# A change to a kernel

A Trainium2 kernel in raw Bass. Each change is traced through the code before it is run; then its result is given, and at the end why.

## The inputs

From the reference program:

~~~python
kernel_name = 'mk_sandwich_d4_jaxref_r8_ea86f2'
~~~

The reference program's inputs, by name, type and shape:

~~~text
L0_attn_x: float32 [8, 512, 128]
L0_attn_wq_w: float32 [128, 128]
L0_attn_wq_b: float32 [128]
L0_attn_wk_w: float32 [128, 128]
L0_attn_wk_b: float32 [128]
L0_attn_wv_w: float32 [128, 128]
L0_attn_wv_b: float32 [128]
L0_attn_wo_w: float32 [128, 128]
L0_attn_wo_b: float32 [128]
L0_attn_qn_w: float32 [8]
L0_attn_kn_w: float32 [8]
L0_ffn_w1_w: float32 [512, 128]
L0_ffn_w1_s: float32 [512]
L0_ffn_w2_w: float32 [512, 128]
L0_ffn_w2_s: float32 [512]
L0_ffn_h1_w: float32 [512, 512]
L0_ffn_h1_s: float32 [512]
L0_ffn_h2_w: float32 [512, 512]
L0_ffn_h2_s: float32 [512]
L0_ffn_w3_w: float32 [128, 512]
L0_ffn_w3_s: float32 [128]
L1_attn_W_qkv: float32 [384, 128]
L1_attn_b_qkv: float32 [384]
L1_ffn_norm_scale: float32 [128]
L1_ffn_gate_w: float32 [32, 128]
L1_ffn_gate_b: float32 [32]
L1_ffn_w1: float32 [32, 256, 128]
L1_ffn_b1: float32 [32, 256]
L1_ffn_w2: float32 [32, 128, 128]
L1_ffn_b2: float32 [32, 128]
L2_attn_norm_in_w: float32 [128]
L2_attn_conv_w: float32 [128, 1, 4]
L2_attn_conv_b: float32 [128]
L2_attn_q_w: float32 [128, 1024]
L2_attn_k_w: float32 [128, 1024]
L2_attn_v_w: float32 [128, 1024]
L2_attn_out_w: float32 [1024, 128]
L2_attn_alpha_w: float32 [128, 1024]
L2_attn_alpha_b: float32 [1024]
L2_attn_beta_w: float32 [128, 16]
L2_attn_beta_b: float32 [16]
L2_attn_head_norm_w: float32 [16, 64]
L2_attn_u1_w: float32 [128, 64]
L2_attn_u1_b: float32 [64]
L2_attn_u2_w: float32 [64, 128]
L2_attn_u2_b: float32 [128]
L2_attn_ff_norm_w: float32 [128]
L2_attn_ff_w1: float32 [128, 512]
L2_attn_ff_w3: float32 [128, 512]
L2_attn_ff_w2: float32 [512, 128]
L2_ffn_ln_w: float32 [128]
L2_ffn_Wg: float32 [128, 8]
L2_ffn_bg: float32 [8]
L2_ffn_W1a: float32 [8, 128, 512]
L2_ffn_b1a: float32 [8, 512]
L2_ffn_W1b: float32 [8, 128, 512]
L2_ffn_b1b: float32 [8, 512]
L2_ffn_W2: float32 [8, 512, 128]
L2_ffn_b2: float32 [8, 128]
L3_attn_Wq: float32 [128, 128]
L3_attn_bq: float32 [128]
L3_attn_Wdown: float32 [128, 32]
L3_attn_bdown: float32 [32]
L3_attn_Wup: float32 [32, 256]
L3_attn_bup: float32 [256]
L3_attn_Wout: float32 [128, 128]
L3_attn_bout: float32 [128]
L3_ffn_Wg: float32 [128, 8]
L3_ffn_gamma: float32 [8, 128]
L3_ffn_beta: float32 [8, 128]
L3_ffn_W1: float32 [8, 128, 512]
L3_ffn_b1: float32 [8, 512]
L3_ffn_W2: float32 [8, 512, 128]
L3_ffn_b2: float32 [8, 128]
~~~

## The kernel

This version passes the check below. Parts that the changes do not touch are left out, as marked.

~~~python
from contextlib import ExitStack
import numpy as np
import concourse.bass as bass
from concourse import mybir
F32 = mybir.dt.float32
I32 = mybir.dt.int32
ALU = mybir.AluOpType
ACT = mybir.ActivationFunctionType
AX = mybir.AxisListType
STAGES = (0, 1, 2, 3, 4, 5, 6, 7)
B, L, D = 8, 512, 128
P = 128
# ... lines 13 to 26 left out
class Core:
    def __init__(self, nc, ctx, A):
        self.nc, self.A = nc, A
        sb = lambda n, s: ctx.enter_context(nc.sbuf_tensor(n, s, F32))
        self.x = sb("x", [P, NT + TB, D])
        self.xn = sb("xn", [P, NT, D])
        self.xT = sb("xT", [P, (B + 1) * L])
        self.ident = sb("ident", [P, P])
        self.beta = sb("beta", [P, B, NT, 2])
        self.mhalf = sb("mhalf", [P, 64])
        self.sems = {}
# ... lines 38 to 43 stand in the diff
    def lasting_sem(self, name):
        if name not in self.sems:
            self.sems[name] = self.ctx.enter_context(self.nc.semaphore(name))
        return self.sems[name]
# ... lines 48 to 51 left out
class Stage:
# ... lines 53 to 56 left out
        core.stage_ctx, core.stage_tag, core.tokens = self.ctx, tag, {}
    def sb(self, name, shape, dt=F32):
        return self.ctx.enter_context(self.c.nc.sbuf_tensor(f"{self.tag}_{name}", shape, dt))
    def load(self, name, shape, group=0):
        t = self.sb(name, shape)
        self.loads.append((t, self.c.A[f"{self.tag}_{name}"], group))
        self.due[group] = self.c.load_counts[group] = self.c.load_counts.get(group, 0) + 16
        return t
    def issue_loads(self, sp):
        for t, src, group in self.loads:
            sp.dma_start(t[:], src).then_inc(self.c.lasting_sem(f"loaded{group}"), 16)
    def wait_loads(self, eng, group=0):
        eng.wait_ge(self.c.lasting_sem(f"loaded{group}"), self.due[group])
# ... lines 70 to 72 left out
    def __init__(self, st, name, eps, rms=False):
        self.st, self.eps, self.rms = st, eps, rms
# ... lines 75 to 108 left out
class Pre:
    def __init__(self, st, inner=None, eps=0.0, gamma=None, both=False, static=False):
        self.st, self.inner, self.gamma, self.both = st, inner, gamma, both
# ... lines 112 to 179 left out
    def pe(self, pe, b):
# ... lines 181 to 184 left out
        for n, src in enumerate(srcs):
# ... lines 186 to 190 left out
            if n == len(srcs) - 1:
                pe.drain().then_inc(self.y_free, 1)
    def act(self, a, b):
# ... lines 194 to 202 left out
        if self.both:
            a.drain().then_inc(self.t_free, 1)
            a.wait_ge(self.t_ready, 1)
            a.sem_clear(self.t_ready)
        a.activation(c.xT[:, bass.ds(b * L, L)], c.ps[7][:], ACT.Identity, scale=scale).then_inc(self.xT_ready, 1)
        a.drain().then_inc(self.t_free, 1)
class Post:
    def __init__(self, st):
        self.st = st
# ... lines 212 to 224 left out
def stage_ffn0(core):
    st = Stage(core, "f0")
# ... lines 227 to 243 left out
    with nc.Block() as block:
        @block.sync
        def _(sp):
            st.issue_loads(sp)
            sp.wait_ge(core.lasting_sem("zeros_ready"), 1)
            for xs, n in zip(core.xs, ROWS):
                for r in range(0, n, P * NT):
                    m = min(P * NT, n - r)
                    sp.dma_start(xs[r:r + m, :].rearrange("(p t) d -> p t d", p=P),
                                 core.xn[:, 0:m // P, :]).then_inc(core.lasting_sem("zeroed"), 16)
        @block.gpsimd
        def _(g):
            ch = Chain(g, core.lasting_sem("pool_chain"))
# ... lines 257 to 265 left out
        def _(pe):
# ... lines 267 to 281 left out
            with pe.Fori(0, B) as b:
                for m in range(1, HC):
                    up(m, c.xT[:, bass.ds(b * L, L)])
                for n, w in enumerate((h1, h2)):
# ... lines 286 to 295 left out
                    pe.drain().then_inc(h_free[n], 1)
# ... lines 297 to 310 left out
                pe.drain().then_inc(h_free[2], 1)
# ... lines 312 to 321 left out
        def _(a):
# ... lines 323 to 326 left out
            def silu(m):
# ... lines 328 to 333 left out
                a.drain().then_inc(free[i], 1)
            pre.act(a, 0)
            silu(0)
            with a.Fori(0, B) as b:
                for m in range(1, HC):
                    silu(m)
                for n, sc in enumerate((g1, g2)):
                    a.wait_ge(h_free[n + 1], 1)
                    a.sem_clear(h_free[n + 1])
                    for m in range(HC):
# ... lines 344 to 347 left out
                        a.drain().then_inc(free[m], 1)
# ... lines 349 to 359 left out
        def _(v):
            ch = Chain(v, core.lasting_sem("dve_chain"))
# ... lines 362 to 368 left out
            def gated(m):
# ... lines 370 to 376 left out
                d = v.drain()
# ... lines 378 to 421 left out
        self.sb = [-(-((n * L * topk + E * (blk - 1)) // blk) // self.BPS) for n in batches]
# ... lines 423 to 460 left out
def stage_routed(core, tag, inner, eps, residual, kind):
    st = Stage(core, tag)
    c, nc = core, core.nc
    s = lambda name: core.lasting_sem(f"{tag}_{name}")
    pl = PLANS[tag]
    E, K, FC, BLK, BPS, SB, G, RING, WR = pl.E, pl.topk, pl.FC, pl.blk, pl.BPS, pl.SB, pl.G, pl.ring, pl.wring
# ... lines 467 to 498 left out
        nb, c1 = st.sb("bias", [P, WR, BPS, 2]), st.sb("c1", [P, 1])
# ... lines 500 to 512 left out
    T_, Y_, R_, C_ = 4, 5, 6, 7
    xs = [c.xs[g][0:pl.sb[g] * L, :] for g in range(G)]
    os = [nc.dram_tensor(f"{tag}_rows_out{g}", (pl.sb[g] * L, D), F32, kind="Internal").ap() for g in range(G)]
# ... lines 516 to 541 left out
    with nc.Block() as block:
        @block.sync
        def _(sp):
            st.issue_loads(sp)
            def weights(k):
                g = pl.group(k)
                q = (k - pl.k0[g]) * BPS
                sp.wait_ge(map_ready, g + 1)
                if k >= WR:
                    sp.wait_ge(d_ps, (k - WR + 1) * FC)
                e = nc.values_load_multi_w_load_instructions(bmap[g][0:1, q:q + BPS], engines=(mybir.EngineType.SP,),
                                                             min_val=0, max_val=E - 1)[1]
                for j in range(BPS):
                    sp.dma_start(w[:, k % WR * BPS + j, :],
                                 c.A[f"{tag}_w"][bass.ds(e[j], 1), :, :].rearrange("o p n -> p (o n)")).then_inc(w_in[k % WR], 16)
            def rows_in(k):
                g = pl.group(k)
                r = (k - pl.k0[g]) * L
                sp.wait_ge(scattered[g], 16 * tiles[g] * K)
                if k >= RING:
                    sp.wait_ge(x_ps, k - RING + 1)
                sp.dma_start(xg[:, k % RING], xs[g][r:r + L, :].rearrange("(p t) d -> p t d", p=P)).then_inc(x_in[k % RING], 16)
# ... lines 564 to 573 left out
        def _(g):
            ch = Chain(g, core.lasting_sem("pool_chain"))
# ... lines 576 to 582 left out
            def gather(i, j, tile):
                n = j * TB + tile
                for k in range(K):
                    g.indirect_dma_start(out=back[:, n, k, :], out_offset=None, in_=os[i],
                                         in_offset=bass.IndirectOffsetOnAxis(ap=idx[i][:, n, k:k + 1], axis=0)).then_inc(got[j], 16)
# ... lines 588 to 745 left out
        def _(a):
            def turned(b, early=False):
# ... lines 748 to 751 left out
                a.activation(xTs[:, b % 2, :], c.ps[bank], ACT.Identity, scale=1.0 if relu else gamma[:, 0:1]).then_inc(xT_ready, 1)
# ... lines 753 to 778 left out
            def front(u):
                k, m, i = u // FC, u % FC, u % DEPTH
                a.wait_ge(a_ps, u + 1)
                if relu:
                    if u >= DEPTH:
                        a.wait_ge(d_ps, u - DEPTH + 1)
                    for j in range(BPS):
                        r = a.activation(h[:, i, cols(j)], c.ps[u % 4][:, cols(j)], ACT.Relu,
                                         bias=w[:, k % WR * BPS + j, pl.BA + m:pl.BA + m + 1])
# ... lines 788 to 792 left out
                if silu:
                    for j in range(BPS):
                        r = a.activation(ta[:, i, cols(j)], c.ps[bank][:, cols(j)], ACT.Silu,
                                         bias=w[:, k % WR * BPS + j, pl.BA + m:pl.BA + m + 1])
# ... lines 797 to 804 left out
                a.drain()
                a.activation(tc[:, i, :], ta[:, i, :], ACT.Sigmoid, scale=-1.702, bias=c1[:]).then_inc(ta_ready, 1)
# ... lines 807 to 851 left out
        def _(v):
            ch = Chain(v, core.lasting_sem("dve_chain"))
# ... lines 854 to 998 left out
            v.wait_ge(core.lasting_sem("zeroed"), 16 * core.zeroing)
# ... lines 1000 to 1067 left out
H, HD = 16, 8
# ... lines 1069 to 1074 left out
def stage_attn0(core):
    st = Stage(core, "a0")
# ... lines 1077 to 1102 left out
    def half(h):
        return slice(h * (P // 2), (h + 1) * (P // 2))
    with nc.Block() as block:
# ... lines 1106 to 1109 left out
        def _(g):
            ch = Chain(g, core.lasting_sem("pool_chain"))
# ... lines 1112 to 1331 left out
        def _(v):
            ch = Chain(v, core.lasting_sem("dve_chain"))
# ... lines 1334 to 1433 left out
def stage_attn1(core):
    st = Stage(core, "a1")
# ... lines 1436 to 1441 left out
    xn, xT = st.sb("xn", [P, 2, TB, D]), st.sb("xT", [P, 2, L])
# ... lines 1443 to 1453 left out
    with nc.Block() as block:
# ... lines 1455 to 1458 left out
        def _(g):
            ch = Chain(g, core.lasting_sem("pool_chain"))
# ... lines 1461 to 1470 left out
        def _(pe):
# ... lines 1472 to 1478 left out
            def queries(b):
                pe.wait_ge(xT_ready, b + 1)
                pe.matmul(c.ps[3][:], wq[:], xT[:, b % 2, :], start=True, stop=True).then_inc(q_ps, 1)
            def keys(b):
                pe.matmul(c.ps[2][:], wk[:], xT[:, b % 2, :], start=True, stop=True).then_inc(k_ps, 1)
# ... lines 1484 to 1547 left out
        def _(a):
            def copy_input(b):
                a.wait_ge(xT_ps, b + 1)
                a.activation(xT[:, b % 2, :], c.ps[7][:], ACT.Copy).then_inc(xT_ready, 1)
            def queries(b):
                a.wait_ge(q_ps, b + 1)
                a.activation(q[:], c.ps[3][:], ACT.Identity, bias=bq[:]).then_inc(q_ready, 1)
            def keys(b):
                a.wait_ge(k_ps, b + 1)
                a.activation(k[:], c.ps[2][:], ACT.Identity, bias=bk[:]).then_inc(k_ready, 1)
# ... lines 1558 to 1582 left out
        def _(v):
            ch = Chain(v, core.lasting_sem("dve_chain"))
# ... lines 1585 to 1644 left out
def stage_attn3(core):
    st = Stage(core, "a3")
# ... lines 1647 to 1659 left out
    xn, xT = st.sb("xn", [P, TB, D]), st.sb("xT", [P, L])
# ... lines 1661 to 1688 left out
    with nc.Block() as block:
# ... lines 1690 to 1693 left out
        def _(g):
            ch = Chain(g, core.lasting_sem("pool_chain"))
# ... lines 1696 to 1739 left out
        def _(pe):
# ... lines 1741 to 1748 left out
            def project(b):
# ... lines 1750 to 1752 left out
                pe.matmul(c.ps[3][0:LAT, :], wd[:], xT[:], start=True, stop=True).then_inc(lat_ps, 1)
# ... lines 1754 to 1762 left out
            def score_sums(n):
# ... lines 1764 to 1771 left out
                pe.drain().then_inc(qk_read, 1)
            def value_sums(n):
# ... lines 1774 to 1782 left out
                pe.drain().then_inc(pv_read, 1)
                if t == TB - 1:
                    pe.drain().then_inc(o_ps, 1)
# ... lines 1786 to 1817 left out
        def _(a):
            st.wait_loads(a)
            def input_norm(b):
# ... lines 1821 to 1823 left out
                for t in range(TB):
                    r = a.activation(xn[:, t, :], c.x[:, b * TB + t, :], ACT.Identity, scale=rstd[:, b % 2, t:t + 1],
                                     bias=shift[:, b % 2, t:t + 1])
                r.then_inc(xn_ready, 1)
            def copy_input(b):
                a.wait_ge(x_ps, b + 1)
                a.activation(xT[:], c.ps[3][:], ACT.Copy).then_inc(xT_ready, 1)
            def copy_latent(b):
                a.wait_ge(lat_ps, b + 1)
                a.activation(lat[:], c.ps[3][0:LAT, :], ACT.Identity, bias=bd[:]).then_inc(lat_ready, 1)
# ... lines 1834 to 1870 left out
        def _(v):
            ch = Chain(v, core.lasting_sem("dve_chain"))
# ... lines 1873 to 1881 left out
            def rotate(b):
# ... lines 1883 to 1892 left out
                half = HD // 2
# ... lines 1894 to 1907 left out
            def centre(n):
# ... lines 1909 to 1913 left out
                v.drain().then_inc(s_read, 1)
# ... lines 1915 to 1975 left out
DH, NPAIR = 64, 8
CH = 64
NC = L // CH
LEVELS = 6
KCONV = 4
# ... lines 1981 to 2003 stand in the diff
        @block.sync
        def _(sp):
            st.issue_loads(sp)
        @block.gpsimd
        def _(g):
            ch = Chain(g, core.lasting_sem("pool_chain"))
# ... lines 2010 to 2017 left out
        def _(pe):
# ... lines 2019 to 2026 left out
            def betas(b):
# ... lines 2028 to 2033 left out
                for u in range(NC):
                    for h in range(2):
                        r = pe.matmul(c.psum[h * DH:(h + 1) * DH, 6 + i, u * NPAIR:(u + 1) * NPAIR],
# ... lines 2037 to 2050 stand in the diff
            a.wait_ge(hp_zero, 1)
            a.sem_clear(hp_zero)
            def conv_in(b):
                i = b % 2
                a.wait_ge(t_ready[i], 1)
                a.sem_clear(t_ready[i])
                a.activation(hp[:, i, pad:], c.ps[4 + i], ACT.Identity, scale=gamma[:]).then_inc(hp_ready[i], 1)
            def silu(b):
                i = b % 2
# ... lines 2060 to 2073 stand in the diff
            ch.reset()
            st.wait_loads(v)
            def first(b):
                n1.dve_stats(v, ch, rows_of(b))
# ... lines 2078 to 2094 left out
            def betas(b):
# ... lines 2096 to 2098 left out
                r = v.tensor_tensor(bt[:, b * NC:(b + 1) * NC, :], c.ps[6 + i][:, 0:NC * NPAIR].rearrange("p (u a) -> p u a", u=NC),
                                    bb[:].unsqueeze(1).broadcast_to((P, NC, NPAIR)), ALU.add)
# ... lines 2101 to 2118 left out
            v.drain().then_inc(b_ready, 1)
    st.ctx.close()
def stage_delta(core):
    st = Stage(core, "e")
    c, nc, s = core, core.nc, core.sem
    load = st.load
    HC = CH // 2
    low = load("low", [P, LEVELS, HC])
    lowi = st.sb("lowi", [P, LEVELS, HC], I32)
    eye = load("eye", [P, CH])
    eyei = st.sb("eyei", [P, CH], I32)
    ow = load("ow", [P, NPAIR, D])
    hnw = load("hnw", [P, NPAIR])
    ones, hm = st.sb("ones", [P, DH]), st.sb("headmask", [P, 2])
    half_power = st.sb("half_power", [P, 16])
    W, hs = st.sb("w", [P, WCOLS]), st.sb("hs", [P, L])
    sq, kn, kqn, kdn = st.sb("sq", [P, 2, L]), st.sb("kn", [P, L]), st.sb("kqn", [P, 2, L]), st.sb("kdn", [P, 2, L])
    al, be, tail, tailn = st.sb("al", [P, L]), st.sb("be", [P, L]), st.sb("tail", [P, L]), st.sb("tailn", [P, L])
    k, kd, kdH, tH = st.sb("k", [P, L]), st.sb("kd", [P, 2, L]), st.sb("kdH", [P, 2, L]), st.sb("tH", [P, TB])
    N = st.sb("N", [P, LEVELS - 1, L])
    T, TT0, TT, TTH = (st.sb(n, [P, L]) for n in ("T", "TT0", "TT", "TTH"))
    Z, ZX, TX, NA = st.sb("Z", [P, NC, HC]), st.sb("ZX", [P, TB, CH]), st.sb("TX", [P, TB, CH]), st.sb("NA", [P, TB, CH])
    AT, ATX = st.sb("AT", [P, L]), st.sb("ATX", [P, TB, 4, CH])
    ket, bvn, bv = st.sb("ket", [P, NC, DH]), st.sb("bvn", [P, NC, DH]), st.sb("bv", [P, NC, DH])
    owp = st.sb("owp", [P, D])
    S, U = st.sb("S", [P, DH]), st.sb("U", [P, 2, DH])
    y, ysq = st.sb("y", [P, L]), st.sb("ysq", [P, L])
    ssb, rk = st.sb("ssb", [P, 2, TB, 2]), st.sb("rk", [P, TB, 2])
    rq = [st.sb(f"rq{n}", [P, 2 * TB]) for n in range(3)]
    su, sums = st.sb("su", [P, TB, 2]), st.sb("sums", [P, 4 * TB])
# ... lines 2149 to 2155 stand in the diff
    d_ps, at_free, gr0_ps, gr_ps, gr_fwd, gr_free = s("diag_ps"), s("AT_free"), s("gram0_ps"), s("gram_ps"), s("gram_seen"), s("gram_free")
    n_ready, lv_ready = s("N_ready"), s("scaled_ready")
    z_ps, z_ready = [s(f"Z{h}_ps") for h in range(2)], [s(f"Z{h}_ready") for h in range(2)]
# ... lines 2159 to 2165 left out
    Z_, T_, G_, H_, O_, Q_, K_, X_ = range(8)
    LAST = B * NPAIR
    UNROLL = 13
    def half(h):
        return slice(h * DH, (h + 1) * DH)
    def chunk(u):
        return slice(u * CH, (u + 1) * CH)
# ... lines 2173 to 2178 left out
    def tails(l, of=tail):
        if l == 0:
            return al[:]
# ... lines 2182 to 2188 left out
    eyes = eye[:].unsqueeze(1).broadcast_to((P, NC, CH))
    with nc.Block() as block_:
        @block_.sync
# ... lines 2192 to 2201 stand in the diff
        def _(g):
            ch = Chain(g, core.lasting_sem("pool_chain"))
            ch.reset()
# ... lines 2205 to 2217 left out
            def hidden(i):
                g.tensor_copy(hs[:], c.xT[:, bass.ds((i % B) * L, L)]).then_inc(hs_ready, 1)
# ... lines 2220 to 2224 left out
            def gated_queries():
                g.wait_ge(al_ready, 1)
                g.sem_clear(al_ready)
                return g.tensor_tensor(kdn[:, 1, :], kqn[:, 1, :], al[:], ALU.mult)
            def gated_keys():
                g.wait_ge(kq_ready, 1)
                g.sem_clear(kq_ready)
                return g.tensor_tensor(kdn[:, 0, :], kqn[:, 0, :], al[:], ALU.mult)
# ... lines 2233 to 2256 left out
            with g.Fori(0, LAST + 1) as i:
# ... lines 2258 to 2270 left out
                g.tensor_copy(owp[:], ow[:, bass.ds(((i + LAST - 1) % LAST) // B, 1), :].rearrange("p o d -> p (o d)"))
# ... lines 2272 to 2295 left out
        def _(pe):
# ... lines 2297 to 2356 left out
            def cross_z():
                pe.wait_ge(t_ready, 1)
                pe.sem_clear(t_ready)
                for t in range(TB):
                    for h in range(2):
                        r = pe.matmul(c.psum[half(h), Z_, chunk(t)], NA[half(h), t, :], T[half(h), chunk(2 * t)], start=True, stop=True)
                r.then_inc(zx_ps, 1)
            def cross_t():
# ... lines 2365 to 2368 left out
                for t in range(TB):
                    for h in range(2):
                        r = pe.matmul(c.psum[half(h), Z_, chunk(TB + t)], ZX[half(h), t, :], TTH[half(h), chunk(2 * t + 1)],
                                      start=True, stop=True)
                r.then_inc(tx_ps, 1)
            def solve(t):
# ... lines 2375 to 2380 left out
                for h in range(2):
                    pe.matmul(c.psum[half(h), H_, P:P + DH], TTH[half(h), chunk(2 * t)], bv[half(h), 2 * t, :], start=True, stop=True)
                for h in range(2):
                    pe.matmul(c.psum[half(h), H_, P + DH:2 * P], TX[half(h), t, :], bv[half(h), 2 * t, :], start=True, stop=False)
                for h in range(2):
                    r = pe.matmul(c.psum[half(h), H_, P + DH:2 * P], TTH[half(h), chunk(2 * t + 1)], bv[half(h), 2 * t + 1, :],
                                  start=False, stop=True)
                r.then_inc(u_ps, 1)
            def state_and_output(t):
                pe.wait_ge(u_ready, 1)
                pe.sem_clear(u_ready)
                if t + 1 < TB:
                    for n in range(2):
                        for h in range(2):
                            r = pe.matmul(c.psum[half(h), H_, 2 * P:2 * P + DH], ket[half(h), 2 * t + n, :], U[half(h), n, :],
                                          start=(n == 0), stop=(n == 1))
                    r.then_inc(s_ps, 1)
                for h in range(2):
                    pe.matmul(c.psum[half(h), O_, block(t)], U[half(h), 0, :], ATX[half(h), t, 0:2, :],
                              start=(t == 0), stop=False, skip_group_check=True)
                for h in range(2):
                    r = pe.matmul(c.psum[half(h), O_, chunk(2 * t + 1)], U[half(h), 1, :], ATX[half(h), t, 2, :],
# ... lines 2403 to 2405 left out
            def from_state(t):
# ... lines 2407 to 2411 left out
                for n in range(2):
                    for h in range(2):
                        r = pe.matmul(c.psum[half(h), H_, chunk(n)], kdH[half(h), 0, chunk(2 * t + n)], S[half(h), :],
                                      start=True, stop=True)
                r.then_inc(p_ps, 1)
                for h in range(2):
                    pe.matmul(c.psum[half(h), O_, block(t)], S[half(h), :], kdH[half(h), 1, block(t)],
                              start=True, stop=False, skip_group_check=True)
            def project_q():
# ... lines 2421 to 2424 left out
                pe.matmul(c.ps[Q_][:], W[:, 0:P], hs[:], start=True, stop=True)
            def project_k():
                pe.matmul(c.ps[K_][:], W[:, P:2 * P], hs[:], start=True, stop=True).then_inc(qk_ps, 1)
            def sums_by_head(of, at, t, done):
                for bank, other in ((X_, 0), (K_, 1)):
                    for h in range(2):
                        a = 1 - h if other else h
                        r = pe.matmul(c.psum[half(a), bank, 2 * at:2 * at + 2], of[half(h), chunk(2 * t + a)], hm[half(h), :],
# ... lines 2433 to 2435 left out
            def square_sums():
                pe.wait_ge(sq_ready, 1)
                pe.sem_clear(sq_ready)
# ... lines 2439 to 2449 stand in the diff
                for h in range(2):
                    r = pe.matmul(c.psum[half(h), X_, :], ones[:], sq[:, h, :], start=True, stop=True)
                r.then_inc(rk_ps, 1)
# ... lines 2453 to 2464 stand in the diff
                    sums_by_head(ysq, t, t, sy_ps if t + 1 == TB else None)
            def output():
                pe.wait_ge(sums_read, 1)
                pe.sem_clear(sums_read)
                pe.wait_ge(bv_read, 1)
                pe.sem_clear(bv_read)
                for t in range(TB):
                    for h in range(2):
                        r = pe.matmul(c.ps[Q_ + h][:, block(t)], y[half(h), block(t)],
                                      owp[half(h), :], start=True, stop=True)
                r.then_inc(out_ps, 1)
            def keys_by_tokens():
                pe.wait_ge(ks_done, 1)
                pe.sem_clear(ks_done)
                for u in range(NC):
                    for h in range(2):
                        r = pe.matmul(c.psum[half(h), X_, chunk(u)], k[half(h), chunk(u)], eye[half(h), :], start=True, stop=True)
                r.then_inc(ke_ps, 1)
# ... lines 2483 to 2493 stand in the diff
            pe.sem_clear(bv_read)
            pe.sem_inc(out_ps, 1)
            pe.sem_inc(ke_ps, 1)
            def step():
# ... lines 2498 to 2517 left out
                state_and_output(1)
                project_k()
                from_state(2)
# ... lines 2521 to 2531 stand in the diff
                z_and_gram(4)
                key_norms()
                state_and_output(3)
# ... lines 2535 to 2541 left out
            with pe.Fori(0, (LAST + 1) // UNROLL):
# ... lines 2543 to 2548 left out
        def _(a):
# ... lines 2550 to 2554 left out
            def squares():
                a.wait_ge(qk_ps, 1)
                a.sem_clear(qk_ps)
                a.activation(sq[:], c.psum[:, Q_:Q_ + 2, :], ACT.Square)
            def raw_qk():
                a.activation(kqn[:, 1, :], c.ps[Q_][:], ACT.Copy)
# ... lines 2561 to 2571 stand in the diff
                a.sem_clear(token)
                if l == 0:
                    a.activation(T[:], c.ps[T_][:], ACT.Copy).then_inc(t_ready, 1)
                else:
                    a.activation(even(T[:], 1 << l), even(c.ps[T_][:], 1 << l), ACT.Copy).then_inc(t_ready, 1)
                    a.drain().then_inc(t_copied, 1)
            def z_copy():
                a.wait_ge(z_ps[0], 1)
                a.sem_clear(z_ps[0])
                a.activation(flat(Z[half(0)]), c.psum[half(1), Z_, 0:NC * HC], ACT.Copy).then_inc(z_ready[0], 1)
            def u_copy():
                a.wait_ge(u_ps, 1)
                a.sem_clear(u_ps)
                a.activation(flat(U), c.ps[H_][:, P:2 * P], ACT.Copy).then_inc(u_ready, 1)
# ... lines 2586 to 2592 stand in the diff
                a.sem_clear(ke_ps)
                a.activation(odd(k[:], 1), odd(kn[:], 1), ACT.Copy).then_inc(k_free, 1)
                a.activation(flat(ket), c.ps[X_][:], ACT.Copy).then_inc(ket_ready, 1)
                a.wait_ge(kd_free, 1)
# ... lines 2597 to 2609 left out
                raw_qk()
                z_copy()
                t_copy(2)
                u_copy()
# ... lines 2614 to 2620 stand in the diff
                a.wait_ge(o_ps, 1)
                a.sem_clear(o_ps)
                a.activation(y[:], c.ps[O_][:], ACT.Copy)
                a.activation(ysq[:], c.ps[O_][:], ACT.Square).then_inc(y_ready, 1)
# ... lines 2625 to 2643 left out
        def _(v):
            ch = Chain(v, core.lasting_sem("dve_chain"))
# ... lines 2646 to 2650 left out
            for h in range(2):
                v.memset(hm[half(h), h:h + 1], 1.0)
# ... lines 2653 to 2655 left out
            v.tensor_tensor(ow[:], ow[:], hnw[:].unsqueeze(2).broadcast_to((P, NPAIR, D)), ALU.mult)
# ... lines 2657 to 2673 left out
            def z_copy():
                v.wait_ge(z_ps[1], 1)
                v.sem_clear(z_ps[1])
                v.tensor_copy(flat(Z[half(1)]), c.psum[half(0), Z_, 0:NC * HC]).then_inc(z_ready[1], 1)
            def transposed(l):
# ... lines 2679 to 2683 left out
                for h in range(2):
                    lo = h * DH
                    r = v.transpose(chunks(TTH[lo:lo + HC, :])[:, :, HC:], chunks(T[lo + HC:lo + DH, :])[:, :, 0:HC])
                r.then_inc(tt_ready, 1)
            def state(t):
                v.wait_ge(s_ps, 1)
                v.sem_clear(s_ps)
                new = c.ps[H_][:, 2 * P:2 * P + DH]
# ... lines 2692 to 2698 left out
            def accumulate(i, h, ts):
                for t in ts:
                    acc = c.xn[:, bass.ds(((i + B - 2) % B) * TB + t, 1), :].rearrange("p o d -> p (o d)")
                    r = v.scalar_tensor_tensor(acc, c.ps[Q_ + h][:, block(t)], su[:, t, h:h + 1], acc, ALU.mult, ALU.add)
                return r
            def sums_in():
                v.wait_ge(ss_ps, 4)
                v.sem_clear(ss_ps)
                ch.link(v.tensor_copy(sums[:], c.ps[K_][:, 0:4 * TB]))
                v.sem_inc(sums_read, 1)
# ... lines 2709 to 2718 left out
                                       c.ident[:].unsqueeze(1).broadcast_to((P, TB, P)),
                                       rk[:, :, h:h + 1].broadcast_to((P, TB, P)), ALU.mult)
            def normed_keys():
# ... lines 2722 to 2730 stand in the diff
                v.wait_ge(bv_moved, 1)
                v.sem_clear(bv_moved)
                v.wait_ge(v_ps, 1)
# ... lines 2734 to 2736 left out
                beta = flat(c.beta[:, :, :, :].rearrange("p a t h -> p a (t h)"))[
                    :, bass.ds(((i % LAST) // B) * B * NC + (i % B) * NC, NC)]
                v.tensor_tensor(bvn[:], c.ps[Q_].rearrange("p (u d) -> p u d", d=DH),
                                beta.unsqueeze(2).broadcast_to((P, NC, DH)), ALU.mult).then_inc(bv_read, 1)
# ... lines 2741 to 2743 left out
            key_scales(1).then_inc(rk_ready, 1)
            normed_keys()
            values(0)
            with v.Fori(0, LAST + 1) as i:
# ... lines 2748 to 2787 left out
                key_scales(1).then_inc(rk_ready, 1)
# ... lines 2789 to 2795 left out
                ch.link(v.scalar_tensor_tensor(sums[:, 0:2 * TB], c.ps[K_][:, 0:2 * TB], 1.0 / DH, rq[0][:], ALU.mult, ALU.add))
                v.sem_inc(sums_read, 1)
                v.scalar_tensor_tensor(su[:].rearrange("p t h -> p (t h)"), c.ps[X_][:, 0:2 * TB], 1.0 / DH,
# ... lines 2799 to 2808 left out
            ch.link(accumulate(LAST + 1, 0, range(TB)))
# ... lines 2810 to 2812 left out
def stage_delta_out(core):
    st = Stage(core, "g")
# ... lines 2815 to 2825 left out
    pair = lambda name: [s(f"{name}{i}") for i in range(2)]
# ... lines 2827 to 2833 left out
    with nc.Block() as block:
# ... lines 2835 to 2838 left out
        def _(g):
            ch = Chain(g, core.lasting_sem("pool_chain"))
# ... lines 2841 to 2947 left out
        def _(a):
            st.wait_loads(a)
            def copy_input(b):
# ... lines 2951 to 2954 left out
                a.drain().then_inc(x_read[i], 1)
            def gate_silu(b):
# ... lines 2957 to 2959 left out
                a.activation(g1[:, i, :], c.ps[2 + i][0:RANK, :], ACT.Silu, bias=u1b[:]).then_inc(g1_ready[i], 1)
# ... lines 2961 to 2977 left out
            a.activation(gs[:].rearrange("p b t d -> p (b t d)"), gs[:].rearrange("p b t d -> p (b t d)"),
                         ACT.Sigmoid).then_inc(gate_ready, 1)
# ... lines 2980 to 2985 left out
        def _(v):
            ch = Chain(v, core.lasting_sem("dve_chain"))
# ... lines 2988 to 2997 left out
            def gate_sum(b):
# ... lines 2999 to 3003 left out
                v.drain().then_inc(g2_read[i], 1)
# ... lines 3005 to 3060 left out
def network(nc, A, out):
    with ExitStack() as ctx:
        core = Core(nc, ctx, A)
        x_loaded, stored = core.lasting_sem("x_loaded"), core.lasting_sem("stored")
        zeros_ready = core.lasting_sem("zeros_ready")
        with nc.Block() as block:
            @block.sync
            def _(sp):
                sp.dma_start(core.x[:, 0:NT, :], A["x"].rearrange("(t p) d -> p t d", p=P)).then_inc(x_loaded, 16)
                sp.dma_start(core.ident[:], A["ident"]).then_inc(x_loaded, 16)
                sp.wait_ge(x_loaded, 32)
# ... lines 3072 to 3078 left out
        with nc.Block() as block:
            @block.sync
            def _(sp):
                sp.dma_start(out.rearrange("(t p) d -> p t d", p=P), core.x[:, 0:NT, :]).then_inc(stored, 16)
                sp.wait_ge(stored, 16)
def kmajor(w):
    k, n = w.shape
    return w.reshape(k // P, P, n).transpose(1, 0, 2)
def columns(v):
    return v.reshape(-1, P).T
def rows(v):
    return np.broadcast_to(v.reshape(1, -1), (P, v.size))
def layout(I):
    A = {"x": I["L0_attn_x"].reshape(B * L, D), "ident": np.eye(P, dtype=np.float32)}
    f = lambda n: I["L0_attn_" + n]
    lag = QB + np.arange(P)[:, None] % QB - np.arange(KW)[None, :]
    early = (np.arange(P)[:, None] < QB) & (np.arange(KW)[None, :] < QB)
    seen = (lag >= 0) & (lag < WIN)
    A.update(a0_wqk=np.concatenate([f("wq_w").T, f("wk_w").T], 1),
             a0_wv=f("wv_w").T.reshape(D, H // 2, 2, HD).transpose(0, 2, 1, 3).reshape(D, 2, D // 2),
             a0_bqk=rows(np.concatenate([f("wq_b"), f("wk_b")])), a0_bvc=np.broadcast_to(f("wv_b")[:, None], (P, P)),
             a0_nw=np.tile(np.stack([f("qn_w"), f("kn_w")], 1), (H, 1)), a0_wo=f("wo_w").T, a0_bo=rows(f("wo_b")),
             a0_headmask=np.tile(np.repeat(np.eye(H // 2, dtype=np.float32), HD, axis=0), (2, 1)),
             a0_window=np.where(np.stack([seen, seen & ~early], 1), 0.0, NEG).astype(np.float32))
    f = lambda n: I["L0_ffn_" + n]
    A.update(f0_w1=f("w1_w").T, f0_w2=f("w2_w").T, f0_s1=columns(f("w1_s")), f0_s2=columns(f("w2_s")),
             f0_g1=columns(f("h1_s")), f0_g2=columns(f("h2_s")), f0_h1=kmajor(f("h1_w").T),
             f0_h2=kmajor(f("h2_w").T), f0_w3=kmajor(f("w3_w").T), f0_s3=rows(f("w3_s")))
    w, bias = I["L1_attn_W_qkv"], I["L1_attn_b_qkv"]
    i = np.arange(P)
    A.update(a1_wq=w[0:D].T, a1_wk=w[D:2 * D].T, a1_wv=w[2 * D:].T, a1_bq=columns(bias[0:D]),
             a1_bk=columns(bias[D:2 * D]), a1_bv=rows(bias[2 * D:]),
             a1_causal=np.where(i[None, :] <= i[:, None], 0.0, NEG).astype(np.float32))
# ... lines 3112 to 3123 stand in the diff
        col = slot // m * 2 * m + m + slot % m
        masks.append(np.arange(P)[:, None] % CH // m == col[None, :] // m - 1)
    A.update(e_hnw=columns(f("head_norm_w").reshape(-1)), e_low=np.stack(masks, 1).astype(np.float32), e_ow=f("out_w").reshape(NPAIR, P, D).transpose(1, 0, 2),
             e_eye=np.tile(np.eye(CH, dtype=np.float32), (2, 1)))
    A.update(g_u1=f("u1_w"), g_u1b=f("u1_b").reshape(RANK, 1), g_u2=f("u2_w"), g_u2b=rows(f("u2_b")),
             g_w1=f("ff_w1"), g_w3=f("ff_w3"), g_w2=kmajor(f("ff_w2")), g_gamma=columns(f("ff_norm_w")))
    f = lambda n: I["L3_attn_" + n]
    up, bup = f("Wup").reshape(LAT, H, 2, HD), f("bup").reshape(H, 2, HD)
    A.update(a3_wq=f("Wq"), a3_bqk=rows(np.stack([f("bq"), bup[:, 0].reshape(D)])).reshape(P, 2, D),
             a3_wd=f("Wdown"), a3_bd=f("bdown").reshape(LAT, 1),
             a3_wkv=up.transpose(0, 2, 1, 3).reshape(LAT, 2 * D), a3_bv=rows(bup[:, 1].reshape(D)),
             a3_wo=f("Wout"), a3_bo=rows(f("bout")))
    inv = (1.0 / 10000.0 ** (np.arange(0, HD, 2, dtype=np.float32) / HD)).astype(np.float32)
    ang = (np.arange(L, dtype=np.float32)[:, None] * inv[None, :]).astype(np.float32)
    tiles = lambda a: a.astype(np.float32).reshape(TB, P, HD).transpose(1, 0, 2)
    A.update(a3_cos=tiles(np.concatenate([np.cos(ang), np.cos(ang)], 1)),
             a3_sin=tiles(np.concatenate([-np.sin(ang), np.sin(ang)], 1)))
    chunks = lambda w: w.reshape(w.shape[0], -1, P, w.shape[2]).transpose(0, 2, 1, 3).reshape(w.shape[0], P, -1)
    def routed(tag, parts, down):
        p = PLANS[tag]
        A[f"{tag}_w"] = np.concatenate(parts, 2)
        A[f"{tag}_wd"] = down.transpose(1, 0, 2)
        A[f"{tag}_tri"] = (i[:, None] < i[None, :]).astype(np.float32)
        A[f"{tag}_thr"] = rows(np.arange(p.most * p.BPS, dtype=np.float32) * p.blk)
        A[f"{tag}_iblk"] = rows(np.arange(max(p.sb) * p.BPS, dtype=np.float32))
    f = lambda n: I["L1_ffn_" + n]
    A.update(m1_gate=f("gate_w").T, m1_gate_b=rows(f("gate_b")), m1_b2=f("b2"), m1_gamma=columns(f("norm_scale")))
# ... lines 3151 to 3153 left out
    A.update(m2_gate=f("Wg"), m2_gate_b=rows(f("bg")), m2_b2=f("b2"), m2_gamma=columns(f("ln_w")))
    routed("m2", [f("W1a"), f("W1b"), chunks(f("b1a")[:, :, None]), chunks(f("b1b")[:, :, None])], chunks(f("W2")))
    f = lambda n: I["L3_ffn_" + n]
    A.update(m3_gate=f("Wg"), m3_gate_b=np.zeros((P, 8), np.float32), m3_b2=f("b2"))
    routed("m3", [f("W1"), chunks(f("b1")[:, :, None]), f("gamma")[:, :, None], f("beta")[:, :, None]], chunks(f("W2")))
    return A
def kernel(**inputs):
# ... lines 3161 to 3163 left out
    arrays = {f"in_{k}": np.ascontiguousarray(a) for k, a in layout({k: np.asarray(a) for k, a in inputs.items()}).items()}
    A = {k[3:]: nc.dram_tensor(k, a.shape, F32, kind="ExternalInput").ap() for k, a in arrays.items()}
    out = nc.dram_tensor("out_0", (B * L, D), F32, kind="ExternalOutput").ap()
    network(nc, A, out)
    r = run_bass_kernel_spmd(nc, [arrays], core_ids=[0])
    return r.results[0]["out_0"].reshape(B, L, D)
~~~

## The check

Each version is built for the chip and then run in the instruction-level simulator with its race detector on. The run must end, and the outputs must be finite and agree with the reference within bounds. A version can fail by a data race, a semaphore race, a deadlock, NaN or inf, wrong values, a read of memory that it has not written, or a refusal by the build. The simulator fills memory that was never written with NaN and refuses most reads of bytes that still belong to an earlier tile. The race detector takes semaphore waits and drains, with what follows from them, as order. Queue order serves between TensorE's matmuls and transposes, except in the row-tile case below; on another engine it does not order a compute instruction's write after an earlier compute instruction's read, whatever the distance. It also counts as data races, when nothing orders them, two engines on one PSUM bank and 32-partition quadrant, reads included; two matmuls from different row tiles of one tiling mode into one bank and quadrant; and two Pool instructions in which different Q7 cores both read or both write the same 16 partitions, the cores being counted from each operand's start partition. A wait on an engine's compute instruction covers its earlier compute instructions. Most reads of SBUF or PSUM bytes last written under another tensor's name are refused, padding included.

## Change 1, to the kernel above

~~~diff
--- before.py
+++ after.py
@@ -38,6 +38,7 @@
         self.load_counts = {}
         self.ctx = ctx
         self.xs = [nc.dram_tensor(f"rows_in{g}", (n, D), F32, kind="Internal").ap() for g, n in enumerate(ROWS)]
+        self.be_rows = nc.dram_tensor("beta_rows", (B * NPAIR, 2 * L), F32, kind="Internal").ap()
         self.zeroing = sum(-(-n // (P * NT)) for n in ROWS)
         self.psum = ctx.enter_context(nc.psum_tensor("psum", [P, 8, L], F32))
         self.ps = [self.psum[:, i, :] for i in range(8)]
@@ -1981,23 +1982,27 @@
 TURNS = B * NPAIR // 2
 DELTA_EPS = 1e-6
 RANK = 64
-WCOLS = 5 * P + 2
+WCOLS = 4 * P + 1
 def stage_delta_in(core):
     st = Stage(core, "d")
     c, nc, s = core, core.nc, core.sem
     gamma, cw, cb = st.load("gamma", [P, 1]), st.load("cw", [P, KCONV]), st.load("cb", [P, 1])
     bw, bb = st.load("betaw", [P, 2 * NPAIR]), st.load("betab", [P, NPAIR])
+    bbr = st.load("betar", [2 * NPAIR, 1])
     n1, n2 = Norm(st, "pre", LN_EPS), Norm(st, "inner", DELTA_EPS, rms=True)
     y1, y2 = st.sb("y1", [P, TB, D]), st.sb("y2", [P, 2, TB, D])
     pad = KCONV - 1
     hp = st.sb("hp", [P, 2, pad + L])
     cv = st.sb("cv", [P, 4, L])
     bt = st.sb("bt", [P, B * NC, NPAIR])
+    br = st.sb("br", [2 * NPAIR, B * L])
     y_ready = [s(f"y{i}_ready") for i in range(2)]
     t_ready, hp_ready = [s(f"turned{i}_ready") for i in range(2)], [s(f"conv_in{i}_ready") for i in range(2)]
     cv_ready, hs_ready = [s(f"conv{i}_ready") for i in range(2)], [s(f"hs{i}_ready") for i in range(2)]
     b_ps, b_ready, b_read = [s(f"beta{i}_ps") for i in range(2)], s("betas_ready"), [s(f"beta{i}_read") for i in range(2)]
     hp_zero = s("hp_zero")
+    br_ps, br_read, br_ready = [s(f"rows{i}_ps") for i in range(2)], [s(f"rows{i}_read") for i in range(2)], s("rows_ready")
+    be_stored = core.lasting_sem("beta_stored")
     def rows_of(b):
         return lambda t: c.x[:, b * TB + t, :]
     with nc.Block() as block:
@@ -2037,14 +2042,23 @@
                                       c.xT[:, b * L + u * CH:b * L + (u + 1) * CH], bw[:, h * NPAIR:(h + 1) * NPAIR],
                                       start=True, stop=True)
                 r.then_inc(b_ps[i], 1)
+            def beta_rows(b):
+                i = b % 2
+                if b >= 2:
+                    pe.wait_ge(br_read[i], 1)
+                    pe.sem_clear(br_read[i])
+                pe.matmul(c.ps[i][0:2 * NPAIR, :], bw[:], c.xT[:, b * L:(b + 1) * L], start=True, stop=True).then_inc(br_ps[i], 1)
             turn(0)
             for b in range(B):
                 if b + 1 < B:
                     turn(b + 1)
                 betas(b)
+                beta_rows(b)
             for i in range(2):
                 pe.wait_ge(b_read[i], 1)
                 pe.sem_clear(b_read[i])
+                pe.wait_ge(br_read[i], 1)
+                pe.sem_clear(br_read[i])
         @block.scalar
         def _(a):
             st.wait_loads(a)
@@ -2060,14 +2074,30 @@
                 a.wait_ge(cv_ready[i], 1)
                 a.sem_clear(cv_ready[i])
                 a.activation(c.xT[:, b * L:(b + 1) * L], cv[:, 2 * i + 1, :], ACT.Silu, bias=cb[:]).then_inc(hs_ready[i], 1)
+            def beta_rows(b):
+                i = b % 2
+                a.wait_ge(br_ps[i], 1)
+                a.sem_clear(br_ps[i])
+                a.activation(br[:, b * L:(b + 1) * L], c.ps[i][0:2 * NPAIR, :], ACT.Identity, bias=bbr[:]).then_inc(br_read[i], 1)
             conv_in(0)
             for b in range(B):
                 if b + 1 < B:
                     conv_in(b + 1)
                 silu(b)
+                if b:
+                    beta_rows(b - 1)
+            beta_rows(B - 1)
+            a.drain()
+            a.activation(br[:], br[:], ACT.Sigmoid).then_inc(br_ready, 1)
+            a.wait_ge(br_ready, 1)
+            a.sem_clear(br_ready)
+            for h in range(2):
+                a.dma_start(c.be_rows[:, h * L:(h + 1) * L].rearrange("(a b) n -> a b n", b=B),
+                            br[h * NPAIR:(h + 1) * NPAIR, :].rearrange("a (b n) -> a b n", b=B)).then_inc(be_stored, 16)
             a.wait_ge(b_ready, 1)
             a.sem_clear(b_ready)
             a.activation(c.beta[:], bt[:].rearrange("p (t h) a -> p a t h", h=2), ACT.Sigmoid)
+            a.wait_ge(be_stored, 32)
         @block.vector
         def _(v):
             ch = Chain(v, core.lasting_sem("dve_chain"))
@@ -2149,7 +2179,8 @@
     w_ready, w_free, hs_ready, hs_free = s("w_ready"), s("w_free"), s("hs_ready"), s("hs_free")
     qk_ps, sq_ready, ss_ps, ss_ready, root_ready = s("qk_ps"), s("sq_ready"), s("ss_ps"), s("ss_ready"), s("root_ready")
     sums_read = s("sums_read")
-    rk_ready, rk_ps, ab_ps, al_ready, be_ready = s("rk_ready"), s("rk_ps"), s("ab_ps"), s("alpha_ready"), s("beta_ready")
+    rk_ready, rk_ps, ab_ps, al_ready = s("rk_ready"), s("rk_ps"), s("ab_ps"), s("alpha_ready")
+    be_ready, be_free = s("beta_ready"), s("beta_free")
     kq_ready, kq_pe, kd_ready = s("kq_ready"), s("kq_to_pe"), s("kd_ready")
     v_ps, bv_read, bv_moved = s("v_ps"), s("v_read"), s("bv_moved")
     k_free, kd_free, even_ready, kn_free, kd_read = s("k_free"), s("kd_free"), s("even_ready"), s("kn_free"), s("kd_read")
@@ -2192,10 +2223,19 @@
         def _(sp):
             st.issue_loads(sp)
             sp.dma_start(W[:], c.A["e_w"][0:P, :]).then_inc(w_ready, 16)
+            sp.wait_ge(core.lasting_sem("beta_stored"), 32)
+            for h in range(2):
+                sp.dma_start(be[half(h), :], c.be_rows[0:1, h * L:(h + 1) * L].broadcast_to((DH, L))).then_inc(be_ready, 16)
             with sp.Fori(0, LAST + 1) as i:
+                sp.wait_ge(be_free, 1)
+                sp.sem_clear(be_free)
+                for h in range(2):
+                    sp.dma_start(be[half(h), :], c.be_rows[bass.ds((i + 1) % LAST, 1), h * L:(h + 1) * L].broadcast_to((DH, L))).then_inc(be_ready, 16)
                 sp.wait_ge(w_free, 1)
                 sp.sem_clear(w_free)
                 sp.dma_start(W[:], c.A["e_w"][bass.ds((((i + 1) % LAST) // B) * P, P), :]).then_inc(w_ready, 16)
+            sp.wait_ge(be_free, 1)
+            sp.sem_clear(be_free)
             sp.wait_ge(w_free, 1)
             sp.sem_clear(w_free)
         @block_.gpsimd
@@ -2439,11 +2479,8 @@
                 for n in range(2):
                     for t in range(TB):
                         sums_by_head(sq[:, n, :], n * TB + t, t, ss_ps if n * TB + t + 1 == 2 * TB else None)
-            def project_gate(n):
-                if n:
-                    pe.wait_ge(sums_read, 1)
-                    pe.sem_clear(sums_read)
-                pe.matmul(c.ps[Q_ + n][:], W[:, (2 + n) * P:(3 + n) * P], hs[:], start=True, stop=True).then_inc(ab_ps, 1)
+            def project_gate():
+                pe.matmul(c.ps[Q_][:], W[:, 2 * P:3 * P], hs[:], start=True, stop=True).then_inc(ab_ps, 1)
             def key_norms():
                 pe.wait_ge(rk_ready, 1)
                 pe.sem_clear(rk_ready)
@@ -2453,12 +2490,14 @@
             def project_v():
                 for u in range(NC):
                     for h in range(2):
-                        r = pe.matmul(c.psum[half(h), Q_, chunk(u)], hs[:, chunk(u)], W[:, 4 * P + h * DH:4 * P + (h + 1) * DH],
+                        r = pe.matmul(c.psum[half(h), Q_, chunk(u)], hs[:, chunk(u)], W[:, 3 * P + h * DH:3 * P + (h + 1) * DH],
                                       start=True, stop=True)
                 r.then_inc(v_ps, 1)
             def head_sums():
                 pe.wait_ge(kq_pe, 1)
                 pe.sem_clear(kq_pe)
+                pe.wait_ge(sums_read, 1)
+                pe.sem_clear(sums_read)
                 pe.wait_ge(y_ready, 1)
                 pe.sem_clear(y_ready)
                 for t in range(TB):
@@ -2483,11 +2522,12 @@
             project_q()
             project_k()
             square_sums()
-            project_gate(0)
-            project_gate(1)
+            project_gate()
             key_norms()
             pe.wait_ge(kq_pe, 1)
             pe.sem_clear(kq_pe)
+            pe.wait_ge(sums_read, 1)
+            pe.sem_clear(sums_read)
             pe.matmul(c.ps[T_][:], W[:, 0:P], hs[:], start=True, stop=True)
             project_v()
             pe.wait_ge(bv_read, 1)
@@ -2521,11 +2561,10 @@
                 z_and_gram(2)
                 square_sums()
                 t_step(2)
-                project_gate(0)
+                project_gate()
                 solve(2)
                 z_and_gram(3)
                 state_and_output(2)
-                project_gate(1)
                 from_state(3)
                 t_step(3)
                 solve(3)
@@ -2561,11 +2600,8 @@
                 a.activation(kn[:], c.ps[K_][:], ACT.Copy).then_inc(sq_ready, 1)
             def gate_alpha():
                 a.wait_ge(ab_ps, 1)
-                a.activation(al[:], c.ps[Q_][:], ACT.Sigmoid, bias=W[:, 5 * P:5 * P + 1]).then_inc(al_ready, 1)
-            def gate_beta():
-                a.wait_ge(ab_ps, 2)
                 a.sem_clear(ab_ps)
-                a.activation(be[:], c.ps[K_][:], ACT.Sigmoid, bias=W[:, 5 * P + 1:5 * P + 2]).then_inc(be_ready, 1)
+                a.activation(al[:], c.ps[Q_][:], ACT.Sigmoid, bias=W[:, 4 * P:4 * P + 1]).then_inc(al_ready, 1)
             def t_copy(l):
                 token = t_ps if l else t0_ready
                 a.wait_ge(token, 1)
@@ -2586,7 +2622,6 @@
             squares()
             raw_qk()
             gate_alpha()
-            gate_beta()
             a.sem_inc(bv_moved, 1)
             with a.Fori(0, LAST + 1) as i:
                 a.wait_ge(ke_ps, 1)
@@ -2614,7 +2649,6 @@
                 gate_alpha()
                 z_copy()
                 t_copy(3)
-                gate_beta()
                 u_copy()
                 z_copy()
                 a.activation(flat(bv), flat(bvn), ACT.Copy).then_inc(bv_moved, 1)
@@ -2722,9 +2756,10 @@
                 v.wait_ge(rk_ps, 1)
                 v.sem_clear(rk_ps)
                 ch.link(v.tensor_tensor(kn[:], kn[:], c.ps[X_][:], ALU.mult))
-                v.wait_ge(be_ready, 1)
+                v.wait_ge(be_ready, 32)
                 v.sem_clear(be_ready)
                 ch.link(v.scalar_tensor_tensor(kqn[:, 0, :], kn[:], -1.0, be[:], ALU.mult, ALU.mult))
+                v.sem_inc(be_free, 1)
                 v.sem_inc(kq_pe, 1)
                 v.sem_inc(kq_ready, 1)
             def values(i):
@@ -3112,12 +3147,12 @@
     f = lambda n: I["L2_attn_" + n]
     A.update(d_gamma=columns(f("norm_in_w")), d_cw=f("conv_w").reshape(D, KCONV), d_cb=columns(f("conv_b")),
              d_betaw=f("beta_w").reshape(D, NPAIR, 2).transpose(0, 2, 1).reshape(D, 2 * NPAIR),
-             d_betab=np.repeat(f("beta_b").reshape(NPAIR, 2).T, DH, axis=0))
+             d_betab=np.repeat(f("beta_b").reshape(NPAIR, 2).T, DH, axis=0),
+             d_betar=f("beta_b").reshape(NPAIR, 2).T.reshape(2 * NPAIR, 1))
     pair = lambda w: w.reshape(w.shape[0], NPAIR, P).transpose(1, 0, 2)
-    each = lambda w: np.repeat(w.reshape(-1, 2 * NPAIR), DH, axis=1)
     perchan = lambda v: v.reshape(NPAIR, P, 1)
-    A["e_w"] = np.concatenate([pair(f("q_w")), pair(f("k_w")), pair(f("alpha_w")), pair(each(f("beta_w"))),
-                               pair(f("v_w")), perchan(f("alpha_b")), perchan(each(f("beta_b")))], 2).reshape(NPAIR * P, WCOLS)
+    A["e_w"] = np.concatenate([pair(f("q_w")), pair(f("k_w")), pair(f("alpha_w")),
+                               pair(f("v_w")), perchan(f("alpha_b"))], 2).reshape(NPAIR * P, WCOLS)
     slot = np.arange(CH // 2)
     masks = []
     for m in (1 << l for l in range(LEVELS)):
~~~

### Trace

**Step 1. Hunks in order.**
- Core: new DRAM tensor `be_rows` (64, 1024).
- Stage d setup: `WCOLS` drops from 642 to 513. New SBUF `bbr` [16,1] and `br` [16,4096]; new tokens `br_ps`, `br_read`, `br_ready`; lasting `beta_stored`.
- Stage d PE: `beta_rows(b)` writes bank `i` (0 or 1), partitions 0:16. Two extra closing waits.
- Stage d ACT: `beta_rows` fills `br`, then a Sigmoid in place, two DMAs to `be_rows` and a wait for 32.
- Stage e tokens: `be_free` is new.
- Stage e SP: loads `be` by broadcast, two DMAs per turn.
- Stage e PE: `project_gate(1)` is gone with its `sums_read` wait. The wait moves to `head_sums` and to the prologue. `project_v` columns become 3P.
- Stage e ACT: `gate_beta` is gone, and `gate_alpha` clears `ab_ps`.
- Stage e DVE: `be_ready` is awaited at 32, and `be_free` is posted.
- Layout: `d_betar` is added and `e_w` is narrowed.

**Step 2. Shapes and layout.**
`bw` columns are ordered h*8+pair, because `d_betaw` is transposed (0,2,1). `d_betar` has the same order. The matmul `c.ps[i][0:2 * NPAIR, :], bw[:], c.xT[...]` gives [16,512], one bank. `br[h*8:(h+1)*8]` viewed as a, b, n goes to `be_rows` row a*8+b, columns h*512 onward.
Stage e reads row (i+1)%64, whose //8 is the pair, as in the `W` load, and whose %8 is the batch. The values agree. `W` has 4*128+1 = 513 columns: q, k, alpha and v, with the bias at 512. `project_v` starts at 384 and the bias slice is 512:513. All agree.

**Step 3. Can the row pipeline in stage d hang or race?**
PE b=0 and b=1 write banks 0 and 1 without a wait. At b=2 PE waits `br_read[0]`. ACT posts it in its trip b=1, after `conv_in(2)` and `silu(1)`; `turn(2)` ran in PE trip 1. At b=7 PE waits `br_read[1]` for row 5, which ACT posts in its trip 6 after `conv_in(7)`, whose `turn(7)` is in PE trip 6.
There are 8 posts per pair of sems against 6+2 waits, and 8 `br_ps` posts against 8 waits. `betas(b)` precedes on PE, and its read of `xT` needs the same data. Its wait line is left out. The printed stage d lines name banks 4 to 7 only; `turn`'s write is not printed. This pipeline closes.

**Step 4. `br` to DRAM and back.**
`a.drain()` stands before `a.activation(br[:], br[:], ACT.Sigmoid)`, and its completion is awaited through `br_ready` before the DMAs. The SBUF source steps partitions in dim 0 only.
ACT waits `be_stored` at 32, both full counts, before the stage closes. SP also waits 32 before reading. The DMA page requires the full completion count, and that is what is used. `br` adds 16 KiB beside roughly 55 KiB of core tensors, so space is no concern.

**Step 5. `be` tokens over the turns.**
SP loads once, then 65 times, 66 pairs in all. `normed_keys` runs once in the prologue and once in each of 65 trips (the loop's call is not printed), which is 66 waits at 32.
`be_free` has 66 posts against 65+1 waits. SP turn 0 can pass at the prologue's post. Turn 1 needs the post from trip 0. The `be_ready` clear precedes `be_free`, which precedes the next DMA. `ch.link` stands between the read of `be` and `v.sem_inc(be_free, 1)`. No overlap of two loads can fill a count wrongly, because the next pair is issued only after that clear, and both halves of a pair must land for 32.

**Step 6. `sums_read` after its move.**
DVE posts it in `sums_in` after copying bank K_, and again after reading the head sums in K_. `head_sums` takes the first post and clears it; only then does it write K_. The second post follows `sy_ps`, hence follows that clear, and `output()` takes it.
In the prologue the single post is taken before `project_v`. `key_norms` now runs before that wait, but it writes X_ and waits `rk_ready`. That token comes from DVE's `key_scales(1)`, after the sums are consumed. This is ordered.

**Step 7. What did the removed `gate_beta` order?**
Formerly `be_ready` was posted by ACT after `gate_alpha` in ACT's queue. DVE waited for it before `v.sem_inc(kq_pe, 1)`, and in the prologue PE waited `kq_pe` before writing Q_ again. So `kq_pe` implied that `gate_alpha` had read `c.ps[Q_]`. Now `be_ready` comes from SP's DMAs. Is there another path?

In the loop, `head_sums` waits `y_ready`, posted by ACT after its `o_ps` wait, which comes later in the body than `gate_alpha()`. A wait on an ACT compute instruction covers its earlier compute instructions, so a Q_ write placed after `head_sums` is ordered.

**Step 8. The same question in the prologue.**
PE: `project_gate()` writes Q_ and posts `ab_ps`; then `key_norms()`; wait `kq_pe`; wait `sums_read`; a matmul into T_; then `project_v()` writes Q_ on both halves.
ACT: `squares()`, `raw_qk()` (ending with `sq_ready`), then `gate_alpha()` reading `c.ps[Q_][:]` and posting `al_ready`.
The paths into PE's waits are these:
- `kq_pe` comes from `normed_keys`, whose whole body is printed: wait `rk_ps` (from PE), wait `be_ready` (DMA), no ACT token.
- `rk_ready` comes from `key_scales(1)`, fed by the sums, hence `square_sums`, hence `sq_ready`, which ACT posts before `gate_alpha`.
- `sums_read` has the same origin.
- `bv_moved` is posted after `gate_alpha`, but DVE takes it in `values(0)`, after `kq_pe` has been posted.

`al_ready` is taken by Pool in `gated_queries`. The only remaining route is Pool finishing `gated_queries` before it serves something `key_scales` needs. Pool's prologue and the DVE lines before `key_scales(1)` are left out. No printed line gives that route.

So ACT's read of bank Q_ and PE's `project_v` write of the same bank and quadrants have no printed order. The PSUM page makes such a pair a collision, which needs a semaphore by bank and quadrant. A long DVE chain between them in time is not an order.

**Step 9. Remaining places.**
`ab_ps` is posted once and cleared once. Its next post is after the next `sq_ready`, which follows the clear in ACT's queue. `W`'s bias column is still read by `gate_alpha`, and the `w_free` line is left out. `be` has no other printed reader.

**Step 10. Weighing.**
Values, counts and the waits around the `be_rows` and `be` DMAs hold. The weak place is the prologue, where `kq_pe` lost its link to ACT when `be_ready` moved to a DMA, leaving `project_v` against `gate_alpha` on bank Q_. Only an unprinted Pool dependency could order it. The forecast is a data race reported on PSUM bank Q_ near the start of stage e.

Verdict before the run: it fails with a data race (chance of passing: 33 in 100).

### Result

The version failed with a data race.

~~~text
PsumBankConflict: PSUM bank conflict (core 0): PE WRITE(psum) and the earlier Activation READ(psum) both use PSUM bank 5, partitions 0-31, and nothing orders them: the earlier instruction is Activation instruction #981 and engine PE is only synchronized with Activation instructions through #980.
Prior Instruction I-26571 : ACT Activation out=[dt.float32@e_al_set:[[512, 128], [1, 512]]] in=[dt.float32@psum_set+2560:[[4096, 128], [1, 512]], dt.float32@e_w_set+512:[[513, 128], [1, 1]], 1, 0] func=ActivationFunctionType.Sigmoid  update:S[e_alpha_ready]++1
Current Instruction I-18835 :  PE Matmult out=[dt.float32@psum_set+2560:[[4096, 64], [1, 64]]] in=[dt.float32@e_w_set+384:[[513, 128], [1, 64]], dt.float32@e_hs_set:[[512, 128], [1, 64]]] start_tensor_calc=True stop_tensor_calc=True tile_size=(128, 64) tile_position=(0, 0) 
~~~

## Trying a fix

Step 8 found this fault. PSUM bank 5 is `Q_`. Activation instruction #981 is the prologue's `gate_alpha`, which posts `e_alpha_ready`; the PE Matmult with weights at `e_w_set+384` is `project_v`. PE is synchronized with Activation only through #980. A repair that leaves both accesses on bank 5 in this order has to give PE a completion of that read.

~~~diff
--- before.py
+++ after.py
@@ -2530,4 +2530,6 @@
             pe.sem_clear(sums_read)
             pe.matmul(c.ps[T_][:], W[:, 0:P], hs[:], start=True, stop=True)
+            pe.wait_ge(y_ready, 1)
+            pe.sem_clear(y_ready)
             project_v()
             pe.wait_ge(bv_read, 1)
@@ -2623,4 +2625,5 @@
             raw_qk()
             gate_alpha()
+            a.drain().then_inc(y_ready, 1)
             a.sem_inc(bv_moved, 1)
             with a.Fori(0, LAST + 1) as i:
~~~

The drain completes after `gate_alpha` has read `Q_`, and PE waits for it before `project_v`. The extra `y_ready` post is cleared before PE can produce the loop's `o_ps`, which ACT awaits before its next post, so counts stay balanced. In the loop `state_and_output(3)` likely orders `project_v` already through `u_ready`. The remaining risk is another order, in a left-out line, that rested on `be_ready` coming from ACT. Chance of passing: 80 in 100.

The patched version passed the check.

The pass confirms that the `y_ready` handoff orders the prologue's read of `Q_` before `project_v()`; the patched version was not run on a chip. It cures the fault: the drain marks completion of the read, and PE waits for it. No allowed overlap between the two is given up: an overlap of `gate_alpha()` with `project_v()` on `Q_` is the fault itself. That `state_and_output(3)` orders the loop's `project_v` was a guess at left-out lines; the pass shows no fault there.

## Why change 1 failed

The deciding rule is in the check and in the Trainium skill's page "PSUM — Partial Sum Buffer": two engines on one bank and quadrant need a semaphore. Before the change, ACT's `gate_beta()` posted `be_ready` behind `gate_alpha()`, and `kq_pe` carried that order to PE.

On a chip an overlap raises `PSUM_COLLISION` and spoils the read, and an early write would replace alpha's input. The norm chain in between makes an actual overlap unlikely in time; not run.

The trace in hindsight. The forecast was right, by the right cause. Step 7 asked what the removed `gate_beta` had ordered, and step 8 named the exact pair on bank Q_.

Steps 7 and 8 are the deciding ones, and they hold. Recounted: 66 pairs of `be` loads, 66 `be_free` posts and 65 + 1 waits, 642 to 513 columns, core tensors near 55 KiB.

Step 8 left a Pool route through unprinted lines open; the message closes it, since PE is synchronized only through #980. Steps 6 and 8 rested partly on the unprinted start of the DVE prologue, and step 7 on the unprinted place of `project_v` in the loop. The patched version adds nothing in the loop and passes.

To carry over. When an engine's instruction is removed and its token is posted by a DMA instead, list the earlier instructions of that engine that the token also covered, and check in the prologue and in the loop separately that each later access by another engine that conflicts with them, on the same SBUF or on the same PSUM bank and quadrant, is still ordered after them, directly or through a chain of waits.
